# Causal cross-attention followed by a top-4 mixture-of-experts feed-forward layer

A Trainium2 kernel in raw Bass, and a series of changes to it. Each change is traced through the code, then its result is given.

The kernel runs masked attention over four batches of 256 tokens, then routes 1024 tokens to four of 16 experts and sums the expert rows into the output. Each engine has its own instruction stream, and semaphores carry every cross-engine order. The tensor engine writes eight PSUM banks: attention scores in banks 0-3, a rotating set of work uses in banks 4-6, and the value product in bank 7; banks are reused later for the routing tables and the experts. Routing builds one-hot tables on the scalar, vector and GpSimd engines, which `slots` multiplies into a block table. GpSimd then gathers token rows from `y_dram` and scatters expert rows to `pair_dram`, 47 blocks in all, except that the last two are summed on chip.

## The inputs

The reference program's inputs, by name, type and shape:

~~~text
x: float32 [4, 256, 256]
ctx_2048: float32 [4, 256, 256]
L0_ffn_router_weight: float32 [16, 256]
L0_ffn_router_bias: float32 [16]
L0_ffn_gate_up_proj: float32 [16, 256, 512]
L0_ffn_gate_up_proj_bias: float32 [16, 512]
L0_ffn_down_proj: float32 [16, 256, 256]
L0_ffn_down_proj_bias: float32 [16, 256]
~~~

## The kernel

This version passes the check below. Parts that the changes do not touch are left out, as marked.

~~~python
import math
from contextlib import ExitStack
import concourse.bass as bass
from concourse import mybir
F32 = mybir.dt.float32
F32R = mybir.dt.float32r
BF16 = mybir.dt.bfloat16
F16 = mybir.dt.float16
U32 = mybir.dt.uint32
I32 = mybir.dt.int32
ALU = mybir.AluOpType
ACT = mybir.ActivationFunctionType
AX = mybir.AxisListType
P = 128
NEG = -1.0e30
EPS = 1e-5
ALPHA = 1.702
LIMIT = 7.0
TOP_K = 4
WARM_UP = 36
def xattn_moe(nc, x, ctx_in, w_router, b_router, w_gu, b_gu, w_dn, b_dn, score_dram, out):
    B, S, D = x.shape
    E = w_router.shape[0]
    H = 16
    HD = D // H
    PAIRS = H // 2
    T = B * S
    NT = T // P
    TB = S // P
    KD = D // P
    F = w_dn.shape[1]
    FD = F // P
    SC = 1.0 / HD ** 0.5
    ST = 64
    UNITS = 6
    W = KD * 2 * F + FD * D
    NB = T * TOP_K // P + E - 1
    NB_PAD = NB + NB % 2
    XG = 6
    LAST = 2
    NS = NB - LAST
    ST_RING, P_RING, O_RING = 4, 12, 4
    HALF = T * TOP_K // 2
    assert (B, TB, KD, FD, E, P * 8) == (4, 2, 2, 2, 16, T)
    y_dram = nc.dram_tensor("y_rows", (T, D + E), F32, kind="Internal").ap()
    pair_dram = nc.dram_tensor("pair_rows", (2 * HALF + 1 + P * NB_PAD, D), F32, kind="Internal").ap()
    with ExitStack() as es:
        def sb(name, shape, dt=F32):
            return es.enter_context(nc.sbuf_tensor(name, shape, dt))
        def sem(name):
            return es.enter_context(nc.semaphore(name))
        ps = es.enter_context(nc.psum_tensor("ps", [P, 8, 512], F32))
        SCORE, WORK, PVB = (0, 1, 2, 3), (4, 5, 6), 7
# ... lines 54 to 152 left out
        with nc.sbuf_tensor("qk_t", [P, 2, 2, PAIRS, S], F32R) as qk_t:
# ... lines 154 to 236 left out
        u_ready = sem("u_ready")
        sig_ready = sem("sig_ready")
        glu_ready = sem("glu_ready")
        h_ready = sem("h_ready")
        ht_full = sem("ht_full")
        ht_ready = sem("ht_ready")
        dn_done = sem("dn_done")
        o_ready = sem("o_ready")
        o_out = [sem(f"o_out{r}") for r in range(O_RING)]
        back = [sem(f"back{t}") for t in range(NT)]
        sum_ready = sem("sum_ready")
        row_hot_ready = sem("row_hot_ready")
        last_full = sem("last_full")
        out_dma = sem("out_dma")
        def fwait(eng, s, n):
            if not isinstance(n, int) or n > 0:
                eng.wait_ge(s, n)
        def slot(b):
            def of(kind, batch, numbers):
                return [(kind, batch, n) for n in numbers]
            old = b - 1
            if b + 1 < B:
                new = b + 1
                order = [("T", new, (0, 1, 2)), ("V", old, (4, 5)), ("T", new, (3, 4, 5)),
                         ("S", b, (0,)), ("V", old, (6, 7)), ("T", new, (6,)),
# ... lines 262 to 284 left out
        PARTS = [(0, NT // 2), (NT // 2, NT - TB), (NT - TB, NT)]
        def t_use(n):
            return (n // 2) % 2, n // 4, n % 2
        def x_use(n):
            half, n = n // 6, n % 6
            if n < 2:
                return 0, n, 4 * half, 4, P
            n -= 2
            return 1, n % 2, 4 * half + 2 * (n // 2), 2, S
        def st_unit(i):
            if i < 4:
                return i % 2, 2 * (i // 2), 2, 0, 0
            return i % 2, 0, 4, 1, P
        uses = [u for u in steps + late if u[0] in "TXMOYLR"]
        slot_of = {u: i for i, u in enumerate(uses)}
        def by_act(n):
            return t_use(n)[2] == 1 or n == 0
# ... lines 302 to 328 left out
        def work_bank(use):
            return bank_of[slot_of[use]]
# ... lines 331 to 342 left out
        def queries_out(eng, b, n):
# ... lines 344 to 352 left out
            else:
                eng.tensor_copy(dst, src).then_inc(work_dve, 1)
        def score_part(half):
            return score_st.rearrange("p t (a c e) -> p t a c e", a=2, c=2)[:, :, :, half, :]
        def score_twice():
            return y_ext[:, :, D:D + E].unsqueeze(2).to_broadcast([P, NT, 2, E])
        def pairs_of(part):
            lo, hi = PARTS[part]
            return range(lo * TOP_K, hi * TOP_K)
        block = es.enter_context(nc.Block())
        @block.sync
        def _(sp):
            def load_weights(e, done):
                sp.dma_start(w_all[:, e, 0:KD * 2 * F].rearrange("p (k n) -> p k n", k=KD),
                             w_gu[e].rearrange("(k p) n -> p k n", p=P)).then_inc(done, 16)
                sp.dma_start(w_all[:, e, KD * 2 * F:W].rearrange("p (k n) -> p k n", k=FD),
                             w_dn[e].rearrange("(k p) n -> p k n", p=P)).then_inc(done, 16)
            for b in range(B):
                sp.dma_start(x_tok[:, TB * b:TB * b + TB, :], x[b].rearrange("(t p) d -> p t d", p=P)
                             ).then_inc(x_in[b], 16)
                if b >= 1:
                    sp.dma_start(ctx_tok[:, TB * b:TB * b + TB, :], ctx_in[b].rearrange("(t p) d -> p t d", p=P)
                                 ).then_inc(ctx_dma[b], 16)
            sp.dma_start(wr_sb[:, :], w_router[:, :]).then_inc(small_in, 16)
            sp.dma_start(br_sb[:, :], b_router.partition_broadcast(P)).then_inc(small_in, 16)
            for a in range(4):
                sp.dma_start(b_down[a * E:(a + 1) * E, :], b_dn[:, :]).then_inc(b_down_in, 16)
            load_weights(0, w_early)
            load_weights(1, w_early)
            for b in range(B):
                for half in range(2):
                    sp.wait_ge(*emptied[slot_of[("M", b, half)]])
                    for s in range(2):
                        sp.dma_start(q_t[64 * s + 32:64 * s + 33, b % 2, 4 * half:4 * half + 4, :].bitcast(F32),
                                     max_t[4 * s:4 * s + 4, b % 2, half, :].bitcast(F32)
                                     ).then_inc(max_rows[b % 2][half], 16)
                    if 2 * b + half < 4:
                        e = 2 + 2 * b + half
                        if e == 4:
                            sp.wait_ge(small_t, 1)
                        load_weights(e, w_early)
                    if b in (1, 2):
                        sp.wait_ge(zero_rows, 1)
                        at = (b - 1) * (HALF + 1) + half * HALF // 2
                        sp.dma_start(pair_dram[at:at + HALF // 2, :].rearrange("(p r) d -> p r d", p=P),
                                     zeros[:, :].unsqueeze(1).to_broadcast([P, HALF // 2 // P, D])
                                     ).then_inc(pairs_zero, 16)
            sp.wait_ge(work_full, slot_of[("T", B - 1, 7)] + 1)
            for half in range(2):
                sp.wait_ge(max_rows[1][half], 64)
            for e in range(10, 14):
                load_weights(e, w_late)
            def biases(par):
                sp.wait_ge(st_full, 2 * UNITS * (B - 1 + par))
                sp.dma_start(bias_all[:, par * E // 2:(par + 1) * E // 2, :],
                             b_gu[par * E // 2:(par + 1) * E // 2, :].partition_broadcast(P)).then_inc(bias_in[par], 16)
            def y_rows(part):
                lo, hi = PARTS[part]
                sp.wait_ge(y_ready, hi)
                sp.wait_ge(score_ready, part + 1)
                sp.dma_start(y_dram[lo * P:hi * P, :].rearrange("(t p) d -> p t d", p=P),
                             y_ext[:, lo:hi, :]).then_inc(y_out, 16)
            biases(0)
            y_rows(0)
            biases(1)
            sp.wait_ge(pv_done, 2 * B)
            for e in (6, 7):
                load_weights(e, w_mid)
            y_rows(1)
            y_rows(2)
            for e in (8, 9):
                load_weights(e, w_mid)
            sp.wait_ge(slots_full, 1)
            sp.wait_ge(x_got[3], 16)
            for e in range(14, 16):
                load_weights(e, w_last)
            sp.wait_ge(xt_full, NB)
            for r in range(O_RING):
                sp.wait_ge(o_out[r], 16 * len(range(r, NS, O_RING)))
            for t in range(NT):
                at = t * TOP_K * P + t // (NT // 2)
                sp.dma_start(planes[:, t, :, :], pair_dram[at:at + TOP_K * P, :].rearrange("(p k) d -> p k d", p=P)
                             ).then_inc(back[t], 16)
            for j in range(4):
                sp.wait_ge(sum_ready, 2 * j + 2)
                sp.dma_start(out[j].rearrange("(t p) d -> p t d", p=P), x_tok[:, 2 * j:2 * j + 2, :]
                             ).then_inc(out_dma, 16)
            sp.wait_ge(out_dma, 64)
        @block.gpsimd
        def _(pool):
            done = [0]
            def step(ins):
                done[0] += 1
                ins.then_inc(pool_step, 1)
            def settle():
                pool.wait_ge(pool_step, done[0])
            step(pool.memset(ident[:, :], 0.0))
            settle()
            pool.affine_select(out=ident[:, :], in_=ident[:, :], compare_op=ALU.not_equal, fill=1.0, base=0,
                               pattern=[[-1, P]], channel_multiplier=1).then_inc(consts, 1)
            step(pool.memset(neg_half[:, :], -0.5))
            def rsqrt(b, which):
                pool.wait_ge(var_ready, B * which + b + 1)
                t = slice(TB * b, TB * b + TB)
                pool.tensor_tensor(rstd[:, which, t], var_eps[:, which, t], neg_half[:, :], ALU.pow
                                   ).then_inc(rstd_ready, 1)
# ... lines 459 to 480 left out
                                       ctx_tok[:, TB * b + t, :].rearrange("p (h d) -> p h d", h=H),
                                       1.0, 1.0, ALU.mult, ALU.mult).then_inc(v_ready, 1)
            def select(u):
                pool.wait_ge(exp_done, u + 1)
                w, n = (S, 2) if u % UNITS < 4 else (P, 4)
                blk = prob[:, u % P_RING, :].rearrange("p (h q) -> p h q", q=w)[:, :, 0:P]
                pool.affine_select(out=blk, in_=blk, compare_op=ALU.is_ge, fill=0.0, base=0,
                                   pattern=[[0, n], [1, P]], channel_multiplier=-1).then_inc(sel_done, 1)
            def ffn_tables():
                pool.iota(iota_c[:, :], pattern=[[1, P]], base=0, channel_multiplier=0,
                          allow_small_or_imprecise_dtypes=True).then_inc(ffn_consts, 1)
                for h in range(2):
                    pool.iota(pair_v[:, h * HALF // P:(h + 1) * HALF // P], pattern=[[TOP_K * P, NT // 2], [(1, -1)[h], TOP_K]],
                              base=(-HALF, TOP_K)[h], channel_multiplier=TOP_K,
                              allow_small_or_imprecise_dtypes=True).then_inc(ffn_consts, 1)
                pool.iota(pair_k[:, :], pattern=[[0, NT], [1, TOP_K]], base=0, channel_multiplier=0,
                          allow_small_or_imprecise_dtypes=True).then_inc(ffn_consts, 1)
                pool.iota(pad_id[:, :], pattern=[[P, NB_PAD]], base=HALF + 1, channel_multiplier=1,
                          allow_small_or_imprecise_dtypes=True).then_inc(ffn_consts, 1)
                pool.iota(row_i[:, :], pattern=[[0, 1]], base=0, channel_multiplier=1).then_inc(ffn_consts, 1)
                pool.memset(ones_b[:, :], 1.0).then_inc(ffn_consts, 1)
                pool.memset(one_f[:, :], 1.0).then_inc(ffn_consts, 1)
                step(pool.memset(before_b[:, :], 0.0))
            def ffn_selects():
                settle()
                pool.affine_select(out=before_b[:, :], in_=before_b[:, :], compare_op=ALU.is_ge, fill=1.0, base=0,
                                   pattern=[[-1, P]], channel_multiplier=1).then_inc(ffn_consts, 1)
                pool.memset(zeros[:, :], 0.0).then_inc(zero_rows, 1)
            def counted(part):
                lo, hi = PARTS[part]
                pool.wait_ge(mask_ready, part + 1)
                pool.tensor_copy(mask_rep[:, lo:hi, :, :],
                                 mask[:, lo:hi, :].unsqueeze(3).to_broadcast([P, hi - lo, E, 8])
                                 ).then_inc(mask_rep_ready, 1)
            def hot_blocks(part, pairs):
                pool.wait_ge(vblk_ready, part + 1)
                for j in pairs:
                    pool.tensor_scalar(vblk_hot[:, j, :], iota_h[:, :], vblk_f[:, j:j + 1],
                                       pair_v[:, j:j + 1], ALU.is_equal, ALU.mult
                                       ).then_inc(vblk_hot_ready, 1)
            stack_pads(0)
            ffn_tables()
# ... lines 523 to 528 left out
            pool.affine_select(out=ident_b[:, :], in_=ident_b[:, :], compare_op=ALU.not_equal, fill=1.0, base=0,
                               pattern=[[-1, P]], channel_multiplier=1).then_inc(consts, 1)
            pool.affine_select(out=mask_diag[:, :, :], in_=mask_diag[:, :, :], compare_op=ALU.is_ge, fill=NEG,
                               base=0, pattern=[[0, 4], [-1, P]], channel_multiplier=1).then_inc(consts, 1)
            for b in range(1, B):
                rsqrt(b, 0)
# ... lines 535 to 550 left out
                    if n == (1 if b == B - 1 else 4) and b >= 1:
                        rsqrt(b - 1, 1)
                    if n == 2 and b + 2 < B:
                        dup(b + 2)
                        stack_low(pool, b + 2)
            counted(0)
            hot_blocks(0, pairs_of(0)[:4])
            counted(1)
            hot_blocks(0, pairs_of(0)[4:8])
            rsqrt(B - 1, 1)
            hot_blocks(0, pairs_of(0)[8:12])
            counted(2)
            hot_blocks(1, pairs_of(1)[4:8])
            hot_blocks(2, pairs_of(2)[0:2])
            pool.wait_ge(score_hi, 1)
            pool.tensor_tensor(score_part(1), score_twice(), score_part(0).bitcast(F32), ALU.subtract
                               ).then_inc(score_lo, 1)
            def gather(i):
                pool.indirect_dma_start(out=xg[:, i % XG, :], out_offset=None, in_=y_dram[:, :],
                                        in_offset=bass.IndirectOffsetOnAxis(ap=slot_tok[:, i:i + 1], axis=0)
                                        ).then_inc(x_got[i % XG], 16)
            def rows_out(i):
                pool.wait_ge(o_ready, i + 1)
                pool.indirect_dma_start(out=pair_dram[:, :],
                                        out_offset=bass.IndirectOffsetOnAxis(ap=slot_row[:, i:i + 1], axis=0),
                                        in_=o_sb[:, i % O_RING, :], in_offset=None).then_inc(o_out[i % O_RING], 16)
            pool.wait_ge(slot_tok_ready, 1)
            pool.wait_ge(y_out, 16 * len(PARTS))
            for i in range(XG):
                gather(i)
# ... lines 581 to 588 left out
        def _(act):
# ... lines 590 to 612 left out
            def exp_unit(u):
                act.wait_ge(st_full, u + 1)
                if u >= P_RING:
                    act.wait_ge(pv_done, u // UNITS - 1)
                act.activation(prob[:, u % P_RING, :], ps[:, u % ST_RING, :], ACT.Exp,
                               scale=SC).then_inc(exp_done, 1)
            def output_t(b, s2):
                act.wait_ge(pv_done, 2 * b + s2 + 1)
                if b >= 1:
                    act.wait_ge(work_full, slot_of[("O", b - 1, TB - 1)] + 1)
                act.activation(o_t[:, 2 * s2:2 * s2 + 2, :], ps[:, PVB, :].rearrange("p (g q) -> p g q", g=2),
                               ACT.Copy).then_inc(o_evac, 1)
            def tokens_turned(b):
                act.wait_ge(work_full, slot_of[("Y", b, 0)] + 1)
                if b >= 2:
                    act.wait_ge(work_full, slot_of[("L", 0, 0)] + 1)
                act.activation(y_t[:, :, b % 2, :],
                               ps[:, work_bank(("Y", b, 0)), :].rearrange("p (k s) -> p k s", k=KD), ACT.Copy
                               ).then_inc(work_act, 1)
# ... lines 632 to 639 left out
            def last_tokens():
                act.wait_ge(neg_mr_ready, 1)
                for t in range(TB):
                    i = TB * (B - 1) + t
                    act.activation(y[:, i, :], x_tok[:, i, :], ACT.Identity, bias=neg_mr[:, t:t + 1],
                                   scale=rstd[:, 1, i:i + 1]).then_inc(y_ready, 1)
            def top_exp(part):
                lo, hi = PARTS[part]
                act.wait_ge(topd_ready, part + 1)
                act.activation(logit_e[:, lo:hi, :], logit_d[:, lo:hi, :], ACT.Exp).then_inc(tope_ready, 1)
            chunks = [0]
            def spread(table, source, part, first, scale, peak):
                act.wait_ge(low_ready, part + 1)
                fwait(act, act_hot_ready, chunks[0])
                for c in range(4):
                    act.activation(low_dist[:, c, :], iota_h[:, :], ACT.Abs, bias=source[:, first + c:first + c + 1],
# ... lines 656 to 658 left out
                act.activation(table[:, first:first + 4, :], low_dist[:, :, :], ACT.Relu, bias=peak,
                               scale=scale).then_inc(act_hot_ready, 1)
            def spread_lows(part, first):
                spread(low_hot, low_f, part, first, -1.0, one_f[:, :])
# ... lines 663 to 674 left out
                        stack_high(b + 2)
                    if n == 5 and b == B - 1:
                        top_exp(0)
                elif kind == "V" and n % 4 == 3:
                    if b == B - 1 and n == 7:
                        act.wait_ge(work_full, slot_of[("X", B - 1, 11)] + 1)
                        spread_lows(0, 0)
                    output_t(b, n // 4)
                elif kind == "Y":
                    tokens_turned(b)
            def scores_turned(half):
                act.wait_ge(score_t_full, half + 1)
                act.activation(score_t[0:4 * E, half * NT // 2:(half + 1) * NT // 2, :], ps[0:4 * E, (7, 5)[half], :]
                               .rearrange("p (t n) -> p t n", n=P), ACT.Copy).then_inc(score_t_ready, 1)
            def spread_highs(part, first):
                act.wait_ge(spread_ready, part)
                spread(vblk_hot, vblk_g, part, first, -2.0 * HALF, pair_v[:, first:first + 1])
            top_exp(1)
            spread_lows(0, 4)
            spread_lows(0, 8)
            x1_turned(0)
            x1_turned(1)
            last_tokens()
            spread_lows(0, 12)
            top_exp(2)
            spread_highs(1, 16)
            spread_highs(2, 28)
            act.wait_ge(score_ready, len(PARTS))
            act.activation(score_part(0), score_twice(), ACT.Copy).then_inc(score_hi, 1)
            act.wait_ge(slots_full, 1)
            act.activation(slots_t[:, :], ps[:, 2, 0:P], ACT.Copy).then_inc(slots_t_ready, 1)
            expert = []
            def bias_in_bank(i):
                if i == 0:
                    act.wait_ge(block_e_ready, 1)
                    act.wait_ge(bias_in[0], 16)
                    act.wait_ge(banks_open, 1)
# ... lines 712 to 721 left out
            def x_turned(i):
                act.wait_ge(xt_full, i + 1)
                fwait(act, gu_done, i - 2)
                act.activation(x_t[:, i % 3, :, :], ps[:, 2 + i % 2, 0:D].rearrange("p (k n) -> p k n", k=KD),
                               ACT.Copy).then_inc(xt_ready, 1)
            def sigmoid(i):
                act.wait_ge(g_ready, i + 1)
                fwait(act, glu_ready, i - 1)
                act.activation(sig[:, i % 2, :], gate[:, i % 2, :], ACT.Sigmoid, scale=ALPHA).then_inc(sig_ready, 1)
            def h_turned(i):
                act.wait_ge(ht_full, i + 1)
                fwait(act, dn_done, i - 1)
                act.activation(hid_t[:, i % 2, :, :], ps[:, 4 + i % 2, 0:F].rearrange("p (k n) -> p k n", k=FD),
                               ACT.Copy).then_inc(ht_ready, 1)
            def weighted(i):
                if i == 0:
                    act.wait_ge(y_out, 16 * len(PARTS))
                act.wait_ge(dn_done, i + 1)
                if i - O_RING < NS:
# ... lines 741 to 773 left out
        def _(dve):
            done = [0]
            def step(ins):
                done[0] += 1
                ins.then_inc(dve_step, 1)
            def settle():
                dve.wait_ge(dve_step, done[0])
            def row_stats(i):
                step(dve.bn_stats(stats[:, i, :], x_tok[:, i, :]))
# ... lines 783 to 789 left out
            def normalise(dst, i, which):
                return dve.tensor_scalar(dst, x_tok[:, i, :], mv[:, i, 0:1], rstd[:, which, i:i + 1],
                                         ALU.subtract, ALU.mult)
            def tokens(b):
                dve.wait_ge(rstd_ready, B + b + 1)
                dve.wait_ge(v_ready, TB * (b + 1))
                for i in range(TB * b, TB * b + TB):
                    normalise(y[:, i, :], i, 1).then_inc(y_ready, 1)
# ... lines 798 to 803 left out
            def row_max(b, n):
# ... lines 805 to 809 left out
                dve.tensor_reduce(neg_max[:, b % 2, t, p0 // 4, s, p0 % 4:p0 % 4 + np_],
                                  ps[:, work_bank(u), :].rearrange("p (a k) -> p a k", k=keys),
                                  AX.X, ALU.max, negate=True).then_inc(work_dve, 1)
            def max_rows_t(b, half):
                u = ("M", b, half)
# ... lines 815 to 852 left out
            def scaled_means():
                t = slice(TB * (B - 1), NT)
                dve.wait_ge(rstd_ready, 2 * B)
                dve.scalar_tensor_tensor(neg_mr[:, :], mv[:, t, 0], -1.0, rstd[:, 1, t], ALU.mult, ALU.mult
                                         ).then_inc(neg_mr_ready, 1)
# ... lines 858 to 865 left out
            def small_weights():
                dve.wait_ge(small_t, 1)
                dve.tensor_copy(wr_t[:, :, :], ps[:, 7, 0:KD * E].rearrange("p (k e) -> p k e", k=KD)
                                ).then_inc(small_done, 1)
# ... lines 870 to 914 left out
                def distances():
                    dve.tensor_tensor(logit_d[:, t, :], logits[:, t, :], top8[:, t, 0:1].to_broadcast([P, m, E]),
                                      ALU.subtract).then_inc(topd_ready, 1)
# ... lines 918 to 947 left out
            def places(part):
                lo, hi = PARTS[part]
                m = hi - lo
                t = slice(lo, hi)
                tk = slice(lo * TOP_K, hi * TOP_K)
                u = ("R", part, 0)
                dve.wait_ge(work_full, slot_of[u] + 1)
                settle()
                ranks = ps[:, work_bank(u), 0:m * E].rearrange("p (t e) -> p t e", e=E)
                dve.tensor_tensor(picked[:, tk, :].rearrange("p (t k) e -> p t k e", k=TOP_K),
                                  onehot[:, tk, :].rearrange("p (t k) e -> p t k e", k=TOP_K),
                                  ranks.unsqueeze(2).to_broadcast([P, m, TOP_K, E]), ALU.mult).then_inc(work_dve, 1)
                dve.wait_ge(*emptied[slot_of[u]])
                step(dve.tensor_reduce(rank_i[:, tk], picked[:, tk, :], AX.X, ALU.max))
                settle()
                step(dve.tensor_scalar(high_i[:, tk], rank_i[:, tk], 7, None, ALU.logical_shift_right))
                step(dve.tensor_scalar(low_i[:, tk], rank_i[:, tk], P - 1, None, ALU.bitwise_and))
                settle()
                dve.scalar_tensor_tensor(vblk_f[:, tk], idx_f[:, t, :].rearrange("p t k -> p (t k)"), 8.0,
                                         high_i[:, tk], ALU.mult, ALU.add).then_inc(vblk_ready, 1)
                dve.tensor_copy(low_f[:, tk], low_i[:, tk]).then_inc(low_ready, 1)
                if part > 0:
                    dve.wait_ge(vblk_ready, part + 1)
                    dve.tensor_tensor(vblk_g[:, tk], vblk_f[:, tk], pair_k[:, tk], ALU.subtract).then_inc(spread_ready, 1)
# ... lines 972 to 983 left out
            def live_blocks():
                dve.wait_ge(count_full, 1)
                step(dve.tensor_scalar(live_f[:, :], ps[:, 3, 0:1], row_thr[:, :], None, ALU.is_gt))
                settle()
                dve.tensor_copy(live_b[:, :], live_f[:, :]).then_inc(live_ready, 1)
# ... lines 989 to 995 left out
            def block_experts():
                dve.wait_ge(block_e_full, 1)
                dve.tensor_scalar(block_e[:, :], ps[:, 6, 0:NB_PAD], -1.0, float(E - 1), ALU.mult, ALU.add
                                  ).then_inc(block_e_ready, 1)
# ... lines 1000 to 1097 left out
            def gate_out(i):
                dve.wait_ge(gu_done, i + 1)
                fwait(dve, glu_ready, i - 1)
                dve.tensor_scalar(gate[:, i % 2, :], ps[:, i % 2, 0:2 * F:2], LIMIT, None, ALU.min
                                  ).then_inc(g_ready, 1)
            def up_out(i):
                fwait(dve, h_ready, i - 1)
                dve.tensor_scalar(up[:, i % 2, :], ps[:, i % 2, 1:2 * F:2], LIMIT, -LIMIT, ALU.min, ALU.max
                                  ).then_inc(u_ready, 1)
            def gated(i):
                dve.wait_ge(sig_ready, i + 1)
                fwait(dve, h_ready, i - 1)
                dve.tensor_tensor(glu[:, i % 2, :], gate[:, i % 2, :], sig[:, i % 2, :], ALU.mult
                                  ).then_inc(glu_ready, 1)
# ... lines 1112 to 1123 left out
            def row_hots(k):
                for n in (2 * k, 2 * k + 1):
                    dve.tensor_scalar(row_hot[n // NT][:, n % NT, :], iota_c[:, :], float(n % NT * P),
                                      last_tok[:, n // NT:n // NT + 1], ALU.add, ALU.is_equal).then_inc(row_hot_ready, 1)
            HOTS = LAST * NT // 2
# ... lines 1129 to 1159 left out
        def _(pe):
            def claim(use):
                i = slot_of[use]
                if before[i] is not None:
                    pe.wait_ge(*emptied[before[i]])
                return work_bank(use)
            def stacks_t(b, n):
# ... lines 1167 to 1173 left out
                for j in range(4):
                    pair = 4 * half + j
                    tr = pe.transpose(ps[:, bank, j * P:(j + 1) * P],
                                      src[:, b % 2, t, 2 * pair:2 * pair + 2, :].bitcast(F32)
                                      .rearrange("p h c -> p (h c)"), ident[:, :])
                tr.then_inc(work_full, 1)
            def row_scores(b, n):
                if n % 2 == 1:
# ... lines 1182 to 1184 left out
                if n % 6 == 0:
                    for m in range(4):
                        pe.wait_ge(*emptied[slot_of[("T", b, 4 * (n // 6) + m)]])
                if n == 0:
                    pe.wait_ge(consts, 15)
# ... lines 1190 to 1196 left out
                for s in range(2):
                    diag = ps[:, banks[s], :].rearrange("p (a k) -> p a k", k=keys)[:, :, keys - P:keys]
                    pe.matmul(diag, ident_b[:, :], mask_diag[:, 0:np_, :], start=False, stop=True,
                              skip_group_check=True).then_inc(work_full, 1)
            def maxima_t(b, half):
                bank = claim(("M", b, half))
                pe.wait_ge(*emptied[slot_of[("X", b, 6 * half + 5)]])
                for t in range(TB):
                    tr = pe.transpose(ps[0:PAIRS, bank, t * P:(t + 1) * P],
                                      neg_max[:, b % 2, t, half, :, :].rearrange("p s a -> p (s a)"), ident[:, :])
                tr.then_inc(work_full, 1)
            def scores(b, n):
                if n % 3 == 0:
# ... lines 1210 to 1213 left out
                for v in range(2):
                    if u < ST_RING and u + v in preamble:
                        pe.wait_ge(*emptied[preamble[u + v]])
                _, p0, np_, kt, q0 = st_unit(i)
                w = S - q0
                for j in range(np_):
                    pair = 4 * s2 + p0 + j
                    for s in range(2):
# ... lines 1222 to 1225 left out
                        if j == np_ - 1:
                            mm.then_inc(st_full, 1)
            def weigh(b, n):
                g, gg, s2 = n // 2, (n // 2) % 2, n // 4
# ... lines 1230 to 1236 left out
                if n % 4 == 0:
                    fwait(pe, o_evac, sg)
                for j in (0, 1) if n % 2 == 0 else (2, 3):
                    s, a = j % 2, j // 2
# ... lines 1241 to 1248 left out
                if n % 4 == 3:
                    mm.then_inc(pv_done, 1)
            def output(b, t):
                bank = claim(("O", b, t))
                pe.wait_ge(o_evac, 2 * (b + 1))
                for g in range(4):
                    tr = pe.transpose(ps[:, bank, g * P:(g + 1) * P], o_t[:, g, t * P:(t + 1) * P], ident[:, :])
                tr.then_inc(work_full, 1)
            def tokens_t(b):
                bank = claim(("Y", b, 0))
                pe.wait_ge(y_ready, TB * (b + 1))
                for k in range(KD):
                    for t in range(TB):
                        tr = pe.transpose(ps[:, bank, (TB * k + t) * P:(TB * k + t + 1) * P],
                                          y[:, TB * b + t, k * P:(k + 1) * P], ident[:, :])
                tr.then_inc(work_full, 1)
            def x1_turn(t):
                i = TB * (B - 1) + t
                bank = claim(("Y", B - 1, t))
                pe.wait_ge(exp_done, 2 * UNITS * B)
                pe.wait_ge(x1_ready, i + 1)
                for k in range(KD):
                    tr = pe.transpose(ps[:, bank, k * P:(k + 1) * P], x_tok[:, i, k * P:(k + 1) * P], ident[:, :])
                tr.then_inc(work_full, 1)
            def logits_of(part, i):
                lo, _ = PARTS[part]
# ... lines 1275 to 1280 left out
            def router_logits(part, i):
                lo, hi = PARTS[part]
                if i == lo:
                    claim(("L", part, 0))
                    if part == 0:
                        pe.wait_ge(small_done, 1)
                if part < 2:
                    pe.wait_ge(*emptied[slot_of[("Y", (hi - 1) // TB, 0)]])
                else:
                    pe.wait_ge(*emptied[slot_of[("Y", B - 1, i - lo)]])
                mm = logits_of(part, i)
                if i == hi - 1:
                    mm.then_inc(work_full, 1)
            def ranks(part):
                lo, hi = PARTS[part]
# ... lines 1296 to 1301 left out
                for t in range(hi - 1):
                    at = max(t + 1, lo)
                    mm = pe.matmul(ps[:, bank, (at - lo) * E:(hi - lo) * E].rearrange("p (t e) -> p t e", e=E), ones_b[:, :],
                                   mask[:, t, :].unsqueeze(1).to_broadcast([P, hi - at, E]),
                                   start=False, stop=True, skip_group_check=True)
                mm.then_inc(work_full, 1)
            def counts():
                pe.wait_ge(mask_rep_ready, len(PARTS))
                pe.wait_ge(exp_done, 2 * UNITS * B)
                for t in range(NT):
                    mm = pe.matmul(ps[:, 3, 0:1], mask_rep[:, t, :, :].rearrange("p e j -> p (e j)"), ones_b[:, 0:1],
                                   start=(t == 0), stop=(t == NT - 1))
                mm.then_inc(count_full, 1)
            def places():
                pe.wait_ge(live_ready, 1)
                pe.matmul(ps[:, 3, 8:9], before_b[:, :], live_b[:, :], start=True, stop=True).then_inc(place_full, 1)
            def slots(part):
                pe.wait_ge(vblk_hot_ready, (12, 16, 18)[part])
                pe.wait_ge(act_hot_ready, (4, 5, 6)[part])
                fwait(pe, low_hot_ready, part)
                pe.wait_ge(late_high_ready, (4, 4, 6)[part])
                if part == 0:
                    pe.wait_ge(exp_done, 2 * UNITS * B)
                for j in pairs_of(part):
                    mm = pe.matmul(ps[:, 2, 0:P], vblk_hot[:, j, :], low_hot[:, j, :], start=(j == 0),
                                   stop=(j == NT * TOP_K - 1))
                if part == len(PARTS) - 1:
                    mm.then_inc(slots_full, 1)
            def block_slots():
                pe.wait_ge(pick_ready, 1)
                pe.wait_ge(tables_ready, 1)
                pe.matmul(ps[:, 6, 0:NB_PAD], expert_of[:, :], pick[:, :], start=True, stop=True,
                          skip_group_check=True).then_inc(block_e_full, 1)
                pe.wait_ge(slots_t_ready, 1)
                pe.matmul(ps[:, 3, 0:NB_PAD], slots_t[:, :], pick[:, :], start=True, stop=True,
                          skip_group_check=True).then_inc(slot_full, 1)
            def fill(bank, times):
                for _ in range(times):
                    pe.matmul(ps[:, bank, :], ident_b[:, :], before_b[:, :].unsqueeze(1).to_broadcast([P, 4, P]),
                              start=True, stop=True)
# ... lines 1342 to 1344 left out
            def router_t():
                pe.wait_ge(wr_centred, 1)
                for k in range(KD):
                    tr = pe.transpose(ps[:, 7, k * E:(k + 1) * E], wr_sb[:, k * P:(k + 1) * P], ident[0:E, 0:E])
                tr.then_inc(small_t, 1)
            for kind, b, n in steps:
                if kind == "D" and n == 3:
# ... lines 1352 to 1370 left out
                elif kind == "D":
                    fill(PVB, n)
                elif kind == "L":
                    router_logits(b, PARTS[b][1] - 1)
                elif kind == "R":
                    ranks(b)
            def open_banks():
                pe.wait_ge(exp_done, 2 * UNITS * B)
                for bank in range(2):
                    mm = pe.matmul(ps[:, bank, :], ident_b[:, :], before_b[:, :].unsqueeze(1).to_broadcast([P, 4, P]),
                                   start=True, stop=True)
                mm.then_inc(banks_open, 1)
            def scores_t(half):
                if half == 0:
                    pe.wait_ge(score_lo, 1)
                    pe.wait_ge(o_evac, 2 * B)
                    pe.wait_ge(*emptied[slot_of[("R", 2, 0)]])
                for t in range(NT // 2):
                    tr = pe.transpose(ps[0:4 * E, (7, 5)[half], t * P:(t + 1) * P],
                                      score_st[:, half * NT // 2 + t, :].bitcast(F32), ident[:, :])
                tr.then_inc(score_t_full, 1)
            def down_rows(j):
                pe.wait_ge(b_stack_ready, 1)
                pe.wait_ge(score_t_ready, 2)
                if j == 2:
                    pe.wait_ge(block_e_ready, 1)
                for t in range(TB):
                    mm = pe.matmul(ps[:, 4 + j, t * D:(t + 1) * D], score_t[0:4 * E, TB * j + t, :], b_stack[0:4 * E, :],
                                   start=(t == 0), stop=True, skip_group_check=True)
                mm.then_inc(b_rows_full, 1)
            x1_turn(0)
            x1_turn(1)
            router_logits(2, NT - 2)
            router_logits(2, NT - 1)
            ranks(2)
            counts()
            open_banks()
            slots(0)
            fill(0, 3)
            slots(1)
            places()
            fill(0, 2)
            slots(2)
            block_slots()
            scores_t(0)
            fill(2, 2)
            scores_t(1)
            fill(2, 2)
            for j in range(4):
                down_rows(j)
            def x_turn(i):
                pe.wait_ge(x_got[i % XG], 16 * (i // XG + 1))
                fwait(pe, xt_ready, i - 1)
                for k in range(KD):
                    tr = pe.transpose(ps[:, 2 + i % 2, k * P:(k + 1) * P], xg[:, i % XG, k * P:(k + 1) * P], ident[:, :])
                tr.then_inc(xt_full, 1)
            def gate_up(i):
                if i == 0:
                    pe.wait_ge(w_early, 6 * 32)
                if i == 6:
                    pe.wait_ge(w_mid, 4 * 32)
                if i == 10:
# ... lines 1433 to 1439 left out
                for k in range(KD):
                    mm = pe.matmul(o, x_t[:, i % 3, k, :],
                                   w_all[:, bass.ds(e, 1), k * 2 * F:(k + 1) * 2 * F].rearrange("p a n -> p (a n)"),
                                   start=False, stop=(k == KD - 1), skip_group_check=True)
                mm.then_inc(gu_done, 1)
            def h_turn(i):
                pe.wait_ge(h_ready, i + 1)
                fwait(pe, ht_ready, i - 1)
                for f in range(FD):
                    tr = pe.transpose(ps[:, 4 + i % 2, f * P:(f + 1) * P], hid[:, i % 2, f * P:(f + 1) * P], ident[:, :])
                tr.then_inc(ht_full, 1)
            def down(i):
                e = pe.value_load(block_e[0:1, i:i + 1], min_val=0, max_val=E - 1)
# ... lines 1453 to 1455 left out
                for f in range(FD):
                    at = KD * 2 * F + f * D
                    mm = pe.matmul(o, hid_t[:, i % 2, f, :],
                                   w_all[:, bass.ds(e, 1), at:at + D].rearrange("p a n -> p (a n)"),
                                   start=(f == 0), stop=(f == FD - 1))
                mm.then_inc(dn_done, 1)
            def open_tail():
                pe.wait_ge(xt_ready, NB)
                for bank in (2, 3):
                    mm = pe.matmul(ps[:, bank, :], ident_b[:, :], before_b[:, :].unsqueeze(1).to_broadcast([P, 4, P]),
                                   start=True, stop=True)
                mm.then_inc(tail_open, 1)
            def last_sum(i):
                k = i - NS
                pe.wait_ge(o_ready, i + 1)
                if k == 0:
                    pe.wait_ge(row_hot_ready, LAST * NT)
                for t in range(NT):
                    if k == 0 and t % TB == 0:
                        pe.wait_ge(x1_put, t // TB + 1)
                    mm = pe.matmul(ps[:, (2, 3, 1, 0)[t // TB], (t % TB) * D:(t % TB + 1) * D],
                                   row_hot[k][:, t, :], o_sb[:, i % O_RING, :],
                                   start=False, stop=(k == LAST - 1), skip_group_check=True)
                    if k == LAST - 1 and t % TB == 1:
                        mm.then_inc(last_full, 1)
            pe.wait_ge(block_e_ready, 1)
            pe.wait_ge(slot_row_ready, 1)
            fill(2, 5)
            x_turn(0)
            x_turn(1)
            for i in range(NB):
                if i == NS + 1:
                    down(i - 2)
                gate_up(i)
                if i >= 2 and i != NS + 1:
                    down(i - 2)
                if i >= 1:
                    h_turn(i - 1)
                if i + 2 < NB:
                    x_turn(i + 2)
# ... lines 1496 to 1503 left out
_INS = ['x', 'ctx_2048', 'L0_ffn_router_weight', 'L0_ffn_router_bias', 'L0_ffn_gate_up_proj',
        'L0_ffn_gate_up_proj_bias', 'L0_ffn_down_proj', 'L0_ffn_down_proj_bias']
def kernel(**inputs):
# ... lines 1507 to 1512 left out
    for name in _INS:
        a = _np.ascontiguousarray(inputs[name])
        arrays[f"in_{name}_dram"] = a
        args.append(nc.dram_tensor(f"in_{name}_dram", a.shape, _mybir.dt.from_np(a.dtype), kind="ExternalInput").ap())
    tokens = args[0].shape[0] * args[0].shape[1]
    scores = nc.dram_tensor("scores_dram", (args[2].shape[0], tokens), _mybir.dt.float32, kind="Internal").ap()
    out = nc.dram_tensor("out_0_dram", args[0].shape, _mybir.dt.float32, kind="ExternalOutput").ap()
# ... lines 1520 to 1523 left out
~~~

## The check

Each version is built for the chip and then run in the instruction-level simulator with its race detector on. The run must end, and the outputs must be finite and agree with the reference within bounds. A version can fail by a data race (a PSUM bank conflict among them), a semaphore race, a deadlock, NaN or inf, wrong values, a read of memory that it has not written, or a refusal by the build. The simulator fills memory that was never written with NaN and refuses most reads of bytes that still belong to an earlier tile.

## Change 1, to the kernel above

~~~diff
--- before.py
+++ after.py
@@ -391,9 +391,9 @@
                         if e == 4:
                             sp.wait_ge(small_t, 1)
                         load_weights(e, w_early)
-                    if b in (1, 2):
+                    if b >= 2:
                         sp.wait_ge(zero_rows, 1)
-                        at = (b - 1) * (HALF + 1) + half * HALF // 2
+                        at = (b - 2) * (HALF + 1) + half * HALF // 2
                         sp.dma_start(pair_dram[at:at + HALF // 2, :].rearrange("(p r) d -> p r d", p=P),
                                      zeros[:, :].unsqueeze(1).to_broadcast([P, HALF // 2 // P, D])
                                      ).then_inc(pairs_zero, 16)
~~~

The change issues the zero-fill DMAs of `pair_dram` one batch iteration later, at b of 2 and 3 in place of 1 and 2, and shifts `at` to match. Two things are to be checked: whether the four DMAs still cover the same rows of `pair_dram` and bring `pairs_zero` to the same total, and whether every write of `rows_out` comes after those zeros have landed.

With HALF = 2048, `at = (b - 2) * (HALF + 1) + half * HALF // 2` gives 0 and 1024 at b = 2, and 2049 and 3073 at b = 3. Each DMA fills 1024 rows, so rows 0-2047 and 2049-4096 are zeroed. Those are the rows that b - 1 gave at b of 1 and 2, and the rows that the `planes` DMAs read. Four increments of 16 again bring `pairs_zero` to 64, each DMA behind `sp.wait_ge(zero_rows, 1)`.

SP issues all four inside the loop over b, ahead of `y_rows(0)`. The zero fills and the `y_rows` DMAs all have 128 as their slowest dimension, so each uses all 16 engines. The Trainium skill's page "DMA: Bandwidth & Descriptors" states that a semaphore increment lands only after every earlier write from that engine. `rows_out` is defined above `pool.wait_ge(slot_tok_ready, 1)` and `pool.wait_ge(y_out, 16 * len(PARTS))`, with no call in between, so every call follows both waits. A `y_out` of 48 needs all three `y_rows` DMAs on every engine, so the zeros have landed before any scatter.

Verdict: it passes the check.

Result: the version passed the check.

## Change 2, on top of change 1

~~~diff
--- before.py
+++ after.py
@@ -1406,16 +1406,16 @@
             counts()
             open_banks()
             slots(0)
-            fill(0, 3)
+            fill(4, 3)
             slots(1)
             places()
-            fill(0, 2)
+            fill(4, 2)
             slots(2)
             block_slots()
             scores_t(0)
-            fill(2, 2)
+            fill(3, 2)
             scores_t(1)
-            fill(2, 2)
+            fill(3, 2)
             for j in range(4):
                 down_rows(j)
             def x_turn(i):
@@ -1480,7 +1480,7 @@
                         mm.then_inc(last_full, 1)
             pe.wait_ge(block_e_ready, 1)
             pe.wait_ge(slot_row_ready, 1)
-            fill(2, 5)
+            fill(3, 5)
             x_turn(0)
             x_turn(1)
             for i in range(NB):
~~~

The change moves the `fill` matmuls from PSUM bank 0 to bank 4 and from bank 2 to bank 3. Two things are to be checked: whether the last work use of bank 4 has been read out before the first `fill(4, 3)`, and whether the `slot_full` result that `block_slots` leaves in bank 3 has been read before `fill(3, 2)` writes there.

The last work uses are claimed by `x1_turn`, `router_logits` and `ranks(2)`. `router_logits` waits for the evacuation of both `("Y", B - 1, i - lo)` uses, and `counts` waits for three `mask_rep_ready`, which follow `mask_ready`. The lines that give `ranks(2)` its bank are left out, but bank 3 alone is enough to fail this version.

`block_slots` ends with a matmul into `ps[:, 3, 0:NB_PAD]` that increments `slot_full`. TensorE cannot read PSUM, so another engine reads those 48 columns, and only after `slot_full`. PE goes on to `scores_t(0)`, which waits for `score_lo`, `o_evac` and `emptied[slot_of[("R", 2, 0)]]`. Pool raises `score_lo` after `score_hi`, which ACT raises ahead of its wait on `slots_full`. The other two are evacuations that precede `slots(2)`. None depends on the read of the slot result.

`fill(3, 2)` therefore writes all 512 columns of bank 3 with `start=True`, unordered with that read. The Trainium skill's page "PSUM — Partial Sum Buffer" calls this a bank collision, which the hardware does not arbitrate.

Verdict: it fails with a data race.

Result: the version failed with a data race.

~~~text
PsumBankConflict: PSUM bank conflict (core 0): DVE READ(ps) and the earlier PE WRITE(ps) both use PSUM bank 3, partitions 0-31, and nothing orders them: the earlier instruction is PE instruction #768 and engine DVE is only synchronized with PE instructions through #756. Two engines may not access one 2048-byte PSUM bank within the same 32-partition quadrant at the same time, reads included and whether or not their bytes overlap (here partitions 0-127 on PE and 0-127 on DVE): the bank is one single-ported RAM per partition and the hardware does not arbitrate. On trn2 the NEFF runs to completion and NRT reports TRAINIUM_NC_ERROR_TYPE_PSUM_COLLISION (NRT_EXEC_COMPLETED_WITH_ERR, code 1004), a colliding read can return corrupted data and a colliding Activation or DVE write is mostly dropped; measured for every pairing of a PE write, an Activation read or write and a DVE read or write in one block, clean across quadrants and across banks. Order the two with a semaphore wait, or put them on different banks. (neuron-cc's scheduler fences such pairs, in a pass concourse does not run; Tile serializes the accesses to each PSUM bank.)
[cut]
~~~

## Change 3, to the kernel above

~~~diff
--- before.py
+++ after.py
@@ -1316,10 +1316,11 @@
                 pe.wait_ge(live_ready, 1)
                 pe.matmul(ps[:, 3, 8:9], before_b[:, :], live_b[:, :], start=True, stop=True).then_inc(place_full, 1)
             def slots(part):
-                pe.wait_ge(vblk_hot_ready, (12, 16, 18)[part])
-                pe.wait_ge(act_hot_ready, (4, 5, 6)[part])
+                if part == 0:
+                    pe.wait_ge(vblk_hot_ready, 12)
+                pe.wait_ge(act_hot_ready, (4, 6, 7)[part])
                 fwait(pe, low_hot_ready, part)
-                pe.wait_ge(late_high_ready, (4, 4, 6)[part])
+                pe.wait_ge(late_high_ready, (4, 4, 8)[part])
                 if part == 0:
                     pe.wait_ge(exp_done, 2 * UNITS * B)
                 for j in pairs_of(part):
@@ -1380,24 +1381,14 @@
                     mm = pe.matmul(ps[:, bank, :], ident_b[:, :], before_b[:, :].unsqueeze(1).to_broadcast([P, 4, P]),
                                    start=True, stop=True)
                 mm.then_inc(banks_open, 1)
-            def scores_t(half):
-                if half == 0:
-                    pe.wait_ge(score_lo, 1)
-                    pe.wait_ge(o_evac, 2 * B)
-                    pe.wait_ge(*emptied[slot_of[("R", 2, 0)]])
-                for t in range(NT // 2):
-                    tr = pe.transpose(ps[0:4 * E, (7, 5)[half], t * P:(t + 1) * P],
-                                      score_st[:, half * NT // 2 + t, :].bitcast(F32), ident[:, :])
-                tr.then_inc(score_t_full, 1)
-            def down_rows(j):
-                pe.wait_ge(b_stack_ready, 1)
-                pe.wait_ge(score_t_ready, 2)
-                if j == 2:
-                    pe.wait_ge(block_e_ready, 1)
-                for t in range(TB):
-                    mm = pe.matmul(ps[:, 4 + j, t * D:(t + 1) * D], score_t[0:4 * E, TB * j + t, :], b_stack[0:4 * E, :],
-                                   start=(t == 0), stop=True, skip_group_check=True)
-                mm.then_inc(b_rows_full, 1)
+            def scores_t():
+                pe.wait_ge(score_ready, len(PARTS))
+                pe.wait_ge(o_evac, 2 * B)
+                pe.wait_ge(*emptied[slot_of[("R", 2, 0)]])
+                for half in range(2):
+                    for t in range(NT // 2):
+                        tr = pe.transpose(ps[0:E, (7, 5)[half], t * P:(t + 1) * P], y_ext[:, half * NT // 2 + t, D:D + E], ident[:, :])
+                    tr.then_inc(score_t_full, 1)
             x1_turn(0)
             x1_turn(1)
             router_logits(2, NT - 2)
@@ -1406,18 +1397,11 @@
             counts()
             open_banks()
             slots(0)
-            fill(0, 3)
             slots(1)
             places()
-            fill(0, 2)
             slots(2)
             block_slots()
-            scores_t(0)
-            fill(2, 2)
-            scores_t(1)
-            fill(2, 2)
-            for j in range(4):
-                down_rows(j)
+            scores_t()
             def x_turn(i):
                 pe.wait_ge(x_got[i % XG], 16 * (i // XG + 1))
                 fwait(pe, xt_ready, i - 1)
~~~

The change gives `slots` new wait counts, makes `scores_t` transpose the E score columns of `y_ext` directly, and drops `down_rows` and four fills. Two things are to be checked: whether `act_hot_ready` and `late_high_ready` reach the counts that `slots` waits for, and whether `scores_t` writes all the PSUM partitions that `scores_turned` reads.

`act_hot_ready` rises by one per `spread` call: `spread_lows` at 0, 4, 8 and 12, `spread_highs(1, 16)` and `spread_highs(2, 28)` make six. `slots(2)` now waits for 7, so PE would park there. `scores_t` writes `ps[0:E, ...]`, 16 partitions, while `scores_turned` reads `ps[0:4 * E, (7, 5)[half], :]`, 64 partitions, so 48 hold older data. The first is a fault, the second only fills partitions of `score_t` that nothing reads once `down_rows` is gone, and PE runs `slots(1)` before either.

`slots(1)` reads `vblk_hot` for pairs 16-23. ACT's `spread_highs(1, 16)` fills 16-19, and Pool's `hot_blocks(1, pairs_of(1)[4:8])` fills 20-23, taking `vblk_hot_ready` from 12 to 16. Of the three `slots` calls, only `slots(0)` still waits on that semaphore, for 12, which the three part-0 calls supply.

PE's latest other order with Pool before `slots(1)` is `mask_rep_ready` of 3 in `counts`, which reaches `counted(2)`, the call just before those blocks. The six `spread` calls wait on `low_ready` and `spread_ready` from DVE, and `late_high_ready` of 4 repeats the wait of `slots(0)`. The matmul on pair 20 reads `vblk_hot` unordered with Pool's write.

Verdict: it fails with a data race.

Result: the version failed with a data race.

~~~text
RaceCondition: Single-core race (core 0)
READ(vblk_hot) without proper synchronization with prior op WRITE(vblk_hot) which is Pool instruction #131, but this READ is only synchronized with Pool instructions through #130.
Prior Instruction I-391 :  PL TensorScalarPtr wait:S[vblk_ready]>=2 out=[dt.float16@vblk_hot_set+2560:[[4096, 128], [1, 128]]] in=[dt.float16@iota_h_set:[[128, 128], [1, 128]], dt.float32@vblk_f_set+20:[[32, 128], [1, 1]], dt.float32@pair_v_set+20:[[32, 128], [1, 1]]] op0=AluOpType.is_equal reverse0=False op1=AluOpType.mult reverse1=False apply_transpose=False is_tensor_scalar_addr=False is_scalar_tensor_tensor=False is_tensor_tensor_scan=False negate_second_output=False  update:S[vblk_hot_ready]++1
[cut]
~~~

## Change 4, to the kernel above

~~~diff
--- before.py
+++ after.py
@@ -490,8 +490,8 @@
                 pool.iota(iota_c[:, :], pattern=[[1, P]], base=0, channel_multiplier=0,
                           allow_small_or_imprecise_dtypes=True).then_inc(ffn_consts, 1)
                 for h in range(2):
-                    pool.iota(pair_v[:, h * HALF // P:(h + 1) * HALF // P], pattern=[[TOP_K * P, NT // 2], [(1, -1)[h], TOP_K]],
-                              base=(-HALF, TOP_K)[h], channel_multiplier=TOP_K,
+                    pool.iota(pair_v[:, h * HALF // P:(h + 1) * HALF // P], pattern=[[TOP_K * P, NT // 2], [(P, -P)[h], TOP_K]],
+                              base=(-HALF, (TOP_K - 1) * P + 1)[h], channel_multiplier=1,
                               allow_small_or_imprecise_dtypes=True).then_inc(ffn_consts, 1)
                 pool.iota(pair_k[:, :], pattern=[[0, NT], [1, TOP_K]], base=0, channel_multiplier=0,
                           allow_small_or_imprecise_dtypes=True).then_inc(ffn_consts, 1)
@@ -560,11 +560,6 @@
             rsqrt(B - 1, 1)
             hot_blocks(0, pairs_of(0)[8:12])
             counted(2)
-            hot_blocks(1, pairs_of(1)[4:8])
-            hot_blocks(2, pairs_of(2)[0:2])
-            pool.wait_ge(score_hi, 1)
-            pool.tensor_tensor(score_part(1), score_twice(), score_part(0).bitcast(F32), ALU.subtract
-                               ).then_inc(score_lo, 1)
             def gather(i):
                 pool.indirect_dma_start(out=xg[:, i % XG, :], out_offset=None, in_=y_dram[:, :],
                                         in_offset=bass.IndirectOffsetOnAxis(ap=slot_tok[:, i:i + 1], axis=0)
@@ -684,7 +679,7 @@
                     tokens_turned(b)
             def scores_turned(half):
                 act.wait_ge(score_t_full, half + 1)
-                act.activation(score_t[0:4 * E, half * NT // 2:(half + 1) * NT // 2, :], ps[0:4 * E, (7, 5)[half], :]
+                act.activation(score_t[0:E, half * NT // 2:(half + 1) * NT // 2, :], ps[0:E, (7, 5)[half], :]
                                .rearrange("p (t n) -> p t n", n=P), ACT.Copy).then_inc(score_t_ready, 1)
             def spread_highs(part, first):
                 act.wait_ge(spread_ready, part)
~~~

The change renumbers the rows in `pair_v`, removes the last two `hot_blocks` calls and the `score_lo` subtraction from GpSimd, and narrows `scores_turned` to E partitions. Two things are to be checked: whether the rows that `pair_v` numbers match the order in which `planes` reads `pair_dram`, and whether `vblk_hot_ready` and `score_lo` reach the counts that the tensor engine waits for.

Within a tile's 512 values, `pair_v` now gives token p and choice k of the first half the value 128k + p in place of 4p + k. The `planes` DMA still splits the rows by `"(p k) d -> p k d"`, which puts token p's choice k at row 4p + k. Row 1 would be numbered for token 1's first choice and be read as token 0's second. That is a wrong sum, but it lies at the end of the kernel.

Pool's remaining `hot_blocks` calls are three of four pairs each for part 0, so `vblk_hot_ready` stops at 12. After `counted(2)` Pool runs to `pool.wait_ge(slot_tok_ready, 1)`. In `slots(1)` PE waits for 16; ACT's `spread` raises `act_hot_ready` instead, so the four missing counts never come.

PE then reaches neither `places`, which raises `place_full`, nor `slots(2)`, which raises `slots_full`. ACT waits for `slots_full` before copying `slots_t`, and SP waits for it before `w_last`. Nobody moves. `slots(2)` would starve for a count of 18, and `scores_t(0)` on `score_lo`, also removed, but both stand behind `slots(1)` on PE.

Verdict: it deadlocks.

Result: the version deadlocked.

~~~text
DeadlockException: Deadlock detected!
simulate(): machine quiescent with 8 timeline(s) still parked — deadlock:
  Core 0: PE is stuck at I-4791 (EventSemaphore, just before kernel.py:1321): vblk_hot_ready (Sem170) is 12 and must be >= 16. Everything found on this core that adds to it has run; PL I-387 (TensorScalarPtr, kernel.py:518) is the last in program order.
  Core 0: DVE is stuck at I-3110 (EventSemaphore, just before kernel.py:987): place_full (Sem177) is 0 and must be >= 1. PE I-4802 (Matmult, kernel.py:1312) would add 1, but comes 10 instructions after I-4791, where PE is stuck.
  Core 0: SP is stuck at I-144 (EventSemaphore, just before kernel.py:366): slots_full (Sem179) is 0 and must be >= 1. PE I-4816 (Matmult, kernel.py:1321) would add 1, but comes 22 instructions after I-4791, where PE is stuck.
[cut]
~~~
